# A change to a kernel

A Trainium2 kernel in Tile. Each change is traced through the code before it is run; then its result is given, and at the end why.

## The inputs

From the reference program:

~~~python
kernel_name = 'mk_decoder_postln_d2_seqx_r8_a44d4e'
~~~

The reference program's inputs, by name, type and shape:

~~~text
x: float32 [32, 128, 128]
ctx_1024: float32 [32, 128, 128]
mask_BxS2_bk0: bool [32, 128]
mask_Bx1xSxS2_ik1: int32 [32, 1, 128, 128]
L0_attn_Wk: float32 [128, 128]
L0_attn_Wv: float32 [128, 128]
L0_attn_Wr: float32 [128, 128]
L0_attn_Wo: float32 [128, 128]
L0_attn_spatial_decay: float32 [128]
L0_attn_spatial_first: float32 [128]
L0_attn_mix_k: float32 [128]
L0_attn_mix_v: float32 [128]
L0_attn_mix_r: float32 [128]
L0_xattn_sa_wq: float32 [128, 1024]
L0_xattn_sa_wk: float32 [128, 1024]
L0_xattn_sa_wv: float32 [128, 1024]
L0_xattn_sa_wo: float32 [1024, 128]
L0_xattn_sa_bo: float32 [128]
L0_xattn_ca_wq: float32 [128, 1024]
L0_xattn_ca_wk: float32 [128, 1024]
L0_xattn_ca_wv: float32 [128, 1024]
L0_xattn_ca_wo: float32 [1024, 128]
L0_xattn_ca_bo: float32 [128]
L0_xattn_ln1_g: float32 [128]
L0_xattn_ln1_b: float32 [128]
L0_xattn_ln2_g: float32 [128]
L0_xattn_ln2_b: float32 [128]
L0_xattn_ln3_g: float32 [128]
L0_xattn_ln3_b: float32 [128]
L0_xattn_fc1_w: float32 [128, 512]
L0_xattn_fc1_b: float32 [512]
L0_xattn_fc2_w: float32 [512, 128]
L0_xattn_fc2_b: float32 [128]
L0_ffn_norm_weight: float32 [128]
L0_ffn_gate_w: float32 [8, 128]
L0_ffn_w1: float32 [8, 256, 128]
L0_ffn_b1: float32 [8, 256]
L0_ffn_w2: float32 [8, 128, 256]
L0_ffn_b2: float32 [8, 128]
L1_attn_Wq: float32 [128, 128]
L1_attn_bq: float32 [128]
L1_attn_Wk: float32 [128, 128]
L1_attn_bk: float32 [128]
L1_attn_Wv: float32 [128, 128]
L1_attn_bv: float32 [128]
L1_attn_Wo: float32 [128, 128]
L1_attn_bo: float32 [128]
L1_xattn_Wq: float32 [128, 128]
L1_xattn_bq: float32 [128]
L1_xattn_Wk: float32 [128, 128]
L1_xattn_bk: float32 [128]
L1_xattn_Wv: float32 [128, 128]
L1_xattn_bv: float32 [128]
L1_xattn_Wo: float32 [128, 128]
L1_ffn_gate_w: float32 [8, 128]
L1_ffn_w1: float32 [8, 128, 448]
L1_ffn_w2: float32 [8, 448, 128]
L1_ffn_w3: float32 [8, 128, 448]
~~~

## The kernel

This version passes the check below. Parts that the changes do not touch are left out, as marked.

~~~python
from contextlib import ExitStack
import numpy as np
import concourse.bass as bass
import concourse.tile as tile
from concourse import mybir
from concourse.masks import make_identity
F32 = mybir.dt.float32
FR = mybir.dt.float32r
BF = mybir.dt.bfloat16
U8 = mybir.dt.uint8
I32 = mybir.dt.int32
AF = mybir.ActivationFunctionType
ALU = mybir.AluOpType
AX = mybir.AxisListType
PSUM = bass.MemoryType.PSUM
NEG = -3.4028234663852886e38
G = 4
GT = G * 128
SHIFT = {1: 0, 2: 0, 3: 4, 4: 0, 5: -24, 6: 8, 7: 0}
CUTS = 2
CAP = 40
W8 = 7
V9 = 5
BUFS = dict(big=5, v=8, qk=3, e=6, pt=4, xs=4, cs=5, xb=2, msk=2, res=2, x=4)
TAG = dict(y="x", rres="res", wstage="xs", sx="xs", sc="cs", mask0="msk", v="v", qk="qk", e="e", p="pt",
           o="big", sxb="xb", sres="res", ctx="res", fx="xs", fxb="v", fh="big", fres="res", x1="x", fres2="res", lt="res",
           mt="res", acc="xb", ct8="msk", mh="v", mres="res", parts="qk", stack="big", ob="v", ax="cs", at="pt", ar="pt",
           ap="e", ok="pt", ares="cs", oT="v", xwo="pt", mi="xb", m="msk", cx="xs", cc="v", xt="pt", xr="v", xp="e",
           xres="cs", pre="big", turn="xs", turnw="v", kT="xs", kh="x", kl="cs", hot="xs", d="big", w="e", hh="e", hl="qk",
           w2="pt", eo="big", kres="v", mx0="xs", mx1="cs", s0="msk", s1="xb", x="x")
BANKS = dict(mm=3, S=2, PT=2, PV=1)
BANK = dict(xT="PT", rproj="mm", rout="mm", vproj="PT", q="mm", k="mm", scores="S", pT="PT", pv="PV",
            oproj="mm", fc1="mm", fc2="S", logits="mm", logitsT="PT", cT="PT", hid="mm", outp="S", b2="PT", bank="PV",
            v9="mm", rope="mm", cross0="mm", cross1="S", mrow="PT", norm="PT", oT="S", aout="PT", one="mm", silu0="mm",
            silu1="S", xout="PT", turn="PT", turnw="PT", count="PT", disp0="S", disp1="mm", h1="mm", h3="S", h13="mm", eo="PT",
            eo0="PT", comb="mm")
L5 = dict(load=-2, pre=0, route=0, hid=4, outp=5, turn=5, post=6, done=7)
L6 = dict(pre=0, rope=2, v=3, part=5, spill=12, take=16, smax=19, mrow=19, mread=4, probs=29, values=30,
          norm=32, oproj=34, done=38)
L7 = dict(pre=1, one=2, v=3, part=4, spill=9, mask=13, take=13, probs=14, values=16, oproj=18, ln=22, done=24)
# ... lines 41 to 46 stand in the diff
        self.get = get
    def __getitem__(self, k):
        return self.get()[k]
class Net:
    def __init__(self, ctx, tc, a, ngroups):
        self.ctx, self.tc, self.nc, self.a, self.ng = ctx, tc, tc.nc, a, ngroups
        nc = self.nc
        self.cst = ctx.enter_context(tc.tile_pool(name="cst", bufs=1))
        self.wp = ctx.enter_context(tc.tile_pool(name="wp", bufs=1))
        self.ps = ctx.enter_context(tc.tile_pool(name="ps", bufs=1, space=PSUM))
        self.sm = ctx.enter_context(tc.tile_pool(name="sm", bufs=3))
        self.dp = ctx.enter_context(tc.tile_pool(name="dp", bufs=1, space=bass.MemoryType.DRAM))
        self.hand = {}
        self.pvz = self.dst = self.spare = self.spare2 = None
        self.wk = ctx.enter_context(tc.tile_pool(name="wk", bufs=1))
        self.ident = self.cst.tile([128, 128], F32, name="ident")
        make_identity(nc, self.ident)
        self.identb = self.cst.tile([128, 128], BF, name="identb")
        nc.gpsimd.tensor_copy(self.identb, self.ident)
        self.mhalf = self.cst.tile([128, G], F32, name="mhalf")
        nc.gpsimd.memset(self.mhalf, -0.5)
        self.rev = self.cst.tile([128, 8], F32, name="rev")
        nc.gpsimd.iota(self.rev, [[-1, 8]], base=8, channel_multiplier=0,
                       allow_small_or_imprecise_dtypes=True)
    def pst(self, use):
        tag = BANK[use]
        return self.ps.tile([128, 512], F32, name=tag, tag=tag, bufs=BANKS[tag])
    def t(self, use, shape=None, dt=F32, p=128):
        tag = TAG[use]
        return self.wk.tile([p] + (shape or [GT]), dt, name=tag, tag=tag, bufs=BUFS[tag])
    def tok(self, tag):
        return self.t(tag, [G, 128])
    def row(self, key, n=128, pool=None):
        t = (pool or self.cst).tile([128, n], F32, name="row_" + key)
        self.nc.sync.dma_start(out=t, in_=self.a[key].partition_broadcast(128))
        return t
    def col(self, key, n=1, pool=None):
        t = (pool or self.cst).tile([128, n], F32, name="col_" + key)
        self.nc.sync.dma_start(out=t, in_=self.a[key])
        return t
    def w8(self, dt=F32):
        return self.wp.tile([128, 2064], dt, name="w8", tag="w8", bufs=W8)
    def load(self, dst, key, lo=0):
        n = dst.shape[-1]
        self.nc.sync.dma_start(out=dst, in_=self.a[key][:, lo:lo + n])
        return dst
    def halves(self, st, hi, lo):
        self.nc.scalar.copy(hi, st)
        self.nc.gpsimd.tensor_tensor(lo, st, hi.bitcast(F32), ALU.subtract)
    def split_slab(self, key, lo=0, n=1024, t=None):
        if t is None:
            t = self.w8(FR)
        hi, lw = t[:, 0:n], t[:, n:2 * n]
        for c in range(0, n, 512):
            m = min(512, n - c)
            st = self.wp.tile([128, 512], F32, name="wst", tag="wst", bufs=1)[:, :m]
            self.nc.sync.dma_start(out=st, in_=self.a[key][:, lo + c:lo + c + m])
# ... lines 104 to 185 left out
    def rwkv_parts(self, g, done, cuts=1):
# ... lines 187 to 215 left out
        def proj(c):
            if c.start == 0:
                some("zb", "za", "sb", "sa")
            zb = st["zb"][:, c]
            nc.gpsimd.memset(zb[:, :, 0:1], 0.0)
            nc.gpsimd.memset(st["za"][:, c, 0:1], 0.0)
            for i in range(3):
                p = r3(self.pst("rproj"))[:, c]
                nc.tensor.matmul(out=p, lhsT=self.rw[:, i * 128:(i + 1) * 128], rhs=st[f"m{i}"][:, c],
                                 start=True, stop=True)
                if i == 0:
                    nc.scalar.activation(zb[:, :, 1:129], p, AF.Exp)
                    nc.scalar.activation(st["eku"][:, c], p, AF.Exp, bias=self.ru)
                elif i == 1:
                    nc.scalar.copy(st["v"][:, c], p)
                else:
                    nc.scalar.activation(st["er"][:, c], p, AF.Exp, scale=-1.0)
# ... lines 233 to 265 left out
        parts = (load, mix, proj, scan, ratio, out, post)
# ... lines 267 to 288 left out
    def xattn_units(self, g, getw, kv, done):
# ... lines 290 to 313 left out
        def proj(p):
            f = slice(p * 128, (p + 1) * 128)
            qp = self.pst("q")
            self.mm3(qp, w["wq"][0][:, f], w["wq"][1][:, f], st["xh"], st["xl"])
            qk = self.t("qk", [2, GT])
            qt, kt = qk[:, 0, :], qk[:, 1, :]
            nc.scalar.copy(qt, qp)
            kp = self.pst("k")
            self.mm3(kp, w["wk"][0][:, f], w["wk"][1][:, f], st["kh"], st["kl"])
            nc.vector.tensor_copy(kt, kp)
            st["q", p] = qt, kt
        def scores(p):
            qt, kt = st.pop(("q", p))
            msk = st["msk"]
            s = [self.pst("scores") for _ in range(2)]
            for b in range(G):
                t = slice(b * 128, (b + 1) * 128)
                for h in range(2):
                    r = slice(h * 64, h * 64 + 64)
                    nc.tensor.matmul(out=s[h][:, t], lhsT=qt[r, t], rhs=kt[r, t], start=True, stop=True)
            es = []
            for h in range(2):
                e = self.t("e")
                mx = self.sm.tile([128, G], F32, name="mx")
                nm = self.sm.tile([128, G], F32, name="nm")
                su = self.sm.tile([128, G], F32, name="su")
                ri = self.sm.tile([128, G], F32, name="ri")
                for b in range(G):
                    t = slice(b * 128, (b + 1) * 128)
                    nc.vector.tensor_tensor_reduce(e[:, t], s[h][:, t], msk[:, t], 1.0, NEG, ALU.add, ALU.max,
                                                   mx[:, b:b + 1])
                nc.gpsimd.tensor_scalar(nm, mx, -0.125, 0.0, ALU.mult, ALU.add)
                for b in range(G):
                    t = slice(b * 128, (b + 1) * 128)
                    nc.scalar.activation(e[:, t], e[:, t], AF.Exp, bias=nm[:, b:b + 1], scale=0.125,
                                         accum_out=su[:, b:b + 1])
                nc.vector.reciprocal(ri, su)
                e3 = e.rearrange("p (b j) -> p b j", j=128)
                nc.gpsimd.tensor_tensor(e3, e3, ri.unsqueeze(2).to_broadcast([128, G, 128]), ALU.mult)
                es.append(e)
            st["e", p] = es
        def values(p):
            es = st.pop(("e", p))
            pts = []
            for h in range(2):
                pt = self.pst("pT")
                for b in range(G):
                    t = slice(b * 128, (b + 1) * 128)
                    nc.tensor.transpose(pt[:, t], es[h][:, t], self.ident)
                ptt = self.t("p")
                if h == 0:
                    nc.scalar.copy(ptt, pt)
                else:
                    nc.vector.tensor_copy(ptt, pt)
                pts.append(ptt)
            st["pt", p] = pts
        def pv(p):
            pts = st.pop(("pt", p))
            o = self.pst("pv")
            for b in range(G):
                t = slice(b * 128, (b + 1) * 128)
                for h in range(2):
                    c = (p % 4) * 128 + h * 64
                    nc.tensor.matmul(out=o[h * 64:h * 64 + 64, t], lhsT=st["v"][p // 4, b][:, c:c + 64],
                                     rhs=pts[h][:, t], start=True, stop=True)
            if p % 4 == 0:
                st["ot", p // 4] = self.t("o", [4, GT])
            ot = st["ot", p // 4][:, p % 4, :]
            if p % 2 == 0:
                nc.scalar.copy(ot, o)
            else:
                nc.vector.tensor_copy(ot, o)
        def again():
            st["x"] = self.getx(g)
        def bias():
            x = st.pop("x")
            st["xb"] = self.tok("sxb")
            nc.gpsimd.tensor_tensor(st["xb"], x, w["bo"].unsqueeze(1).to_broadcast([128, G, 128]), ALU.add)
        def oproj():
            o = self.pst("oproj").rearrange("p (b d) -> p b d", d=128)
            for b in range(G):
                for p in range(8):
                    nc.tensor.matmul(out=o[:, b, :], lhsT=st["ot", p // 4][:, p % 4, b * 128:(b + 1) * 128],
                                     rhs=w["wo"][:, p * 128:(p + 1) * 128], start=p == 0, stop=p == 7)
            res = self.tok("sres")
            nc.vector.tensor_tensor(res, o, st["xb"], ALU.add)
# ... lines 400 to 407 stand in the diff
                    u.append((LAG["v0"] + b // 2, lambda b=b: vproj(0, b)))
            if p < 4:
                u.append((LAG["v1"], lambda b=p: vproj(1, b)))
            if p == 5:
                u += [(LAG["pv"], again), (LAG["pv"] + 1, bias)]
            if p == 7:
                u += [(LAG["oproj"], oproj), (LAG["oproj"] + 1, lambda: done(st["ln"]()))]
            units.append(u)
        return units
    def ctx_load(self, g):
        t = self.t("ctx")
        self.nc.sync.dma_start(out=t, in_=self.a["ctxT"][:, g * GT:(g + 1) * GT])
        return t
    def fc_w(self):
        w = {"gb": (self.row("ln3_g"), self.row("ln3_b"))}
        self.wx = self.w8(FR)
        w["f1"] = self.split_slab("fc1_w", 0, 512, self.wx)
        w["f2"] = self.load(self.w8()[:, 0:512] if self.spare2 is None else self.spare2, "fc2_w")
        w["b1"] = self.col("fc1_b", 4)
        w["b2"] = self.row("fc2_b")
        return w
    def fc_parts(self, g, getw, done):
        nc = self.nc
        w = Later(getw)
        st = {}
        def load():
            st["x"] = self.getx(g)
        def pre():
            x = st["x"]
            st["xh"], st["xl"] = self.split(self.xT_ps(x), "fx")
            xb = self.tok("fxb")
            nc.gpsimd.tensor_tensor(xb, x, w["b2"].unsqueeze(1).to_broadcast([128, G, 128]), ALU.add)
            st["xb"] = xb
        def fc1(f):
            c = slice(f * 128, (f + 1) * 128)
            hp = self.pst("fc1")
            self.mm3(hp, w["f1"][0][:, c], w["f1"][1][:, c], st["xh"], st["xl"])
            if f == 0:
                st["h"] = self.t("fh", [4, GT])
            nc.scalar.activation(st["h"][:, f, :], hp, AF.Gelu, bias=w["b1"][:, f:f + 1])
        def fc2():
            o = self.pst("fc2").rearrange("p (b d) -> p b d", d=128)
            for b in range(G):
                for f in range(4):
                    nc.tensor.matmul(out=o[:, b, :], lhsT=st["h"][:, f, b * 128:(b + 1) * 128],
                                     rhs=w["f2"][:, f * 128:(f + 1) * 128], start=f == 0, stop=f == 3)
            res = self.tok("fres")
            nc.vector.tensor_tensor(res, o, st["xb"], ALU.add)
            st["ln"] = self.ln(res, 1e-5, w["gb"])
            st["x1"] = self.tok("x1")
            nc.sync.dma_start(out=st["x1"], in_=self.x1[g])
        def post():
            res = self.tok("fres2")
            nc.vector.tensor_tensor(res, st["ln"](), st["x1"], ALU.add)
            st["ln"] = self.ln(res, 1e-5)
        return [load, pre] + [lambda f=f: (fc1(f), fc1(f + 1)) for f in (0, 2)] + [fc2, post,
                                                                                         lambda: done(st["ln"]())]
# ... lines 465 to 692 left out
    def att_units(self, g, getw, done):
# ... lines 694 to 734 left out
        def smax(j):
            b, pq = j // 2, j % 2
            s = cross(j, 0)
            if j == 0:
                st["mx"] = sm.tile([128, 2, 2, 8, 2], F32, name="amx", bufs=3)
            for par in range(2):
                nc.vector.reduce_max(st["mx"][:, b // 2, par, pq * 4:pq * 4 + 4, b % 2],
                                     s[par].rearrange("p (k j) -> p k j", j=128), AX.X)
        def mrow(h):
            tp = self.pst("mrow")
            nc.tensor.transpose(tp[0:32, 0:128], st["mx"][:, h].rearrange("p a q b -> p (a q b)"), self.ident)
            p = sm.tile([32, 2, 128], BF, name="m2", bufs=2)
            nc.scalar.activation(p[:, 0, :], tp[0:32, 0:128], AF.Copy, scale=-1.0)
            nc.vector.scalar_tensor_tensor(p[:, 1, :], tp[0:32, 0:128], -1.0, p[:, 0, :], ALU.mult, ALU.subtract)
            st["m", h] = p
        def mwrite(h):
            d = self.dp.tile([2, 32, 128], BF, name="d_m", tag="d_m", bufs=4)
            nc.sync.dma_start(out=d.rearrange("a r i -> r a i"), in_=st.pop(("m", h)))
            st["m", h] = d
        def mread(h):
            d = st.pop(("m", h))
            for par in range(2):
                nc.sync.dma_start(out=st["s", h][par * 64 + 48:par * 64 + 50, :, 0, :],
                                  in_=d[:, par * 16:par * 16 + 16, :].rearrange("a (q b) i -> a q (b i)", b=2))
        def probs(j):
            s = cross(j, 1)
            st["p", j] = []
            for par in range(2):
                p = self.t("ap")
                nc.scalar.activation(p, s[par], AF.Exp, scale=8 ** -0.5)
                st["p", j].append(p)
        def values(j):
            st["ob", j // 2] = self.values9(j, st["v", j // 2], st.pop(("p", j)), st.get(("ob", j // 2)))
        def norm(b):
            ob = st.pop(("ob", b))
            tp = self.pst("norm")
            for s in range(4):
                nc.tensor.transpose(tp[:, s * 128:(s + 1) * 128], ob[:, s * 128:(s + 1) * 128], self.ident)
            tv = tp.rearrange("p (h c) -> p h c", c=32)
            r = sm.tile([128, 16], F32, name="ar")
            nc.vector.reciprocal(r, tv[:, :, 8])
            if b == 0:
                st["ok"] = self.t("ok", [G, 16, 8])
            nc.vector.tensor_tensor(st["ok"][:, b], tv[:, :, 0:8], r.unsqueeze(2).to_broadcast([128, 16, 8]), ALU.mult)
        def again():
            st["x"] = self.getx(g)
        def bias():
            st["res"] = self.tok("ares")
            nc.gpsimd.tensor_tensor(st["res"], st.pop("x"), bc(w["bo"]), ALU.add)
        def oproj():
            tp = self.pst("oT")
            for b in range(G):
                nc.tensor.transpose(tp[:, b * 128:(b + 1) * 128], st["ok"][:, b].rearrange("p h d -> p (h d)"),
                                    self.ident)
            oT = self.t("oT")
            nc.scalar.copy(oT, tp)
            o = self.pst("aout").rearrange("p (b d) -> p b d", d=128)
            for b in range(G):
                nc.tensor.matmul(out=o[:, b, :], lhsT=oT[:, b * 128:(b + 1) * 128], rhs=w["wo"],
                                 start=True, stop=True)
            res = st.pop("res")
            nc.vector.tensor_tensor(res, o, res, ALU.add)
            st["ln"] = self.ln(res, 1e-5, act=True)
# ... lines 798 to 805 stand in the diff
                for i in range(2):
                    u += [(L6["rope"] + 4 * i, lambda i=i: rope(i, 0)), (L6["rope"] + 2 + 4 * i, lambda i=i: rope(i, 1)),
                          (L6["part"] + 4 * i, lambda i=i: part(i))]
            if j % 4 == 0:
                u.append((L6["take"], lambda h=h: take(h)))
            if j % 4 == 3:
                m = L6["mrow"]
                u += [(m, lambda h=h: mrow(h)), (m + 2, lambda h=h: mwrite(h)), (m + L6["mread"], lambda h=h: mread(h))]
            if odd:
                u.append((L6["norm"], lambda b=j // 2: norm(b)))
            if j == 5:
                u += [(L6["norm"] - 2, again), (L6["norm"], bias)]
            if j == 7:
                o = L6["oproj"]
                u += [(o, oproj), (L6["done"], lambda: done(st["ln"](), nc.scalar))]
            units.append([p if len(p) > 2 else (*p, -p[0]) for p in u])
        return units
    def xat_w(self):
        w = {}
        if not hasattr(self, "wx"):
            self.wx = self.w8(FR)
        w["w"] = self.split_slab("x1_w", 0, 384, self.wx[:, 1024:1792])
        w["wo"] = self.load(self.t("xwo"), "x1_wo")
        self.nc.gpsimd.tensor_scalar(w["wo"], w["wo"], 0.5 * 8 ** -0.5, 0.0, ALU.mult, ALU.add)
        w["bv"] = (self.w9 if hasattr(self, "w9") else self.pad9())[:, 640:768]
        self.nc.sync.dma_start(out=w["bv"], in_=self.a["x1_bv"].partition_broadcast(128))
        w["b"] = self.col("x1_b", 2)
        return w
    def xat_units(self, g, getw, done):
        nc = self.nc
        w = Later(getw)
        st = {}
        b3 = lambda t: t.rearrange("p (b s) -> p b s", s=128)
        def load():
            st["x"] = self.getx(g)
            st["c"] = self.ctx_load(g)
        def mload():
            st["mi"] = self.t("mi", [G, 128], I32)
            nc.sync.dma_start(out=st["mi"], in_=self.a["mask1"][:, g * G:(g + 1) * G, :])
        def mask():
            st["m"] = self.t("m", [G, 128], BF)
            nc.vector.tensor_scalar(st["m"], st.pop("mi"), 0.0, -1e9, ALU.is_equal, ALU.mult)
        def pre():
            st["xh"], st["xl"] = self.split(self.xT_ps(st.pop("x")), "cx")
            st["kh"], st["kl"] = self.split(st.pop("c"), "cc")
        def one(i, xh, xl):
            f = slice(i * 128, i * 128 + 128)
            qp = self.pst("one")
            self.mm3(qp, w["w"][0][:, f], w["w"][1][:, f], xh, xl)
            t1 = self.t("xt")
            nc.scalar.activation(t1, qp, AF.Identity, bias=w["b"][:, i:i + 1])
            st["t", i] = t1
        def part(i):
            if i == 0:
                st["p"] = self.parts()
            self.parts3(st.pop(("t", i)), [st["p"][:, a, i, :] for a in range(3)], self.t("xr"), i == 1)
        def spill():
            st["d"] = self.spill(g + self.ng, st.pop("p"))
        def take(h):
            st["s", h] = self.stack(st["d"], h)
        def vproj(b):
            st["v", b] = self.v9proj(g + self.ng, b, st["kh"], st["kl"], w["w"][0][:, 256:384], w["w"][1][:, 256:384],
                                     w["bv"])
        def probs(j):
            b, pq = j // 2, j % 2
            t = slice(b % 2 * 128, b % 2 * 128 + 128)
            s = [self.pst("silu1" if j % 2 else "silu0") for _ in range(2)]
            for par in range(2):
                nc.tensor.matmul(out=s[par], lhsT=self.identb,
                                 rhs=st["m"][:, b, :].unsqueeze(1).to_broadcast([128, 4, 128]), start=True, stop=False)
            for k in range(4):
                for par in range(2):
                    r = slice(par * 64, par * 64 + 64)
                    nc.tensor.matmul(out=s[par][:, k * 128:(k + 1) * 128], lhsT=st["s", b // 2][r, pq * 4 + k, 1, t],
                                     rhs=st["s", b // 2][r, pq * 4 + k, 0, t], start=False, stop=k == 3)
            ps = []
            for par in range(2):
                p = self.t("xp")
                nc.scalar.activation(p, s[par], AF.Tanh, scale=0.5 * 8 ** -0.5)
                nc.vector.scalar_tensor_tensor(p, p, 1.0, s[par], ALU.add, ALU.mult)
                ps.append(p)
            st["p", j] = ps
        def values(j):
            st["ob", j // 2] = self.values9(j, st["v", j // 2], st.pop(("p", j)), st.get(("ob", j // 2)))
        def oproj(b):
            ob = st.pop(("ob", b))
            if b == 0:
                st["op"] = self.pst("xout").rearrange("p (b d) -> p b d", d=128)
            for s in range(4):
                nc.tensor.matmul(out=st["op"][:, b, :], lhsT=ob[:, s * 128:(s + 1) * 128],
                                 rhs=w["wo"][:, s * 128:(s + 1) * 128], start=s == 0, stop=s == 3)
            if b == G - 2:
                st["x"] = self.getx(g)
            if b == G - 1:
                res = self.tok("xres")
                nc.vector.tensor_tensor(res, st["op"], st["x"], ALU.add)
# ... lines 902 to 908 stand in the diff
                for i in range(2):
                    u += [(L7["one"] + 2 * i, lambda i=i: one(i, *((st["kh"], st["kl"]) if i else (st["xh"], st["xl"])))),
                          (L7["part"] + 2 * i, lambda i=i: part(i))]
            if j % 4 == 0:
                u.append((L7["take"], lambda h=j // 4: take(h)))
            if j % 2:
                u.append((L7["oproj"], lambda b=j // 2: oproj(b)))
            if j == 7:
                u += [(L7["ln"], lambda: st.update(y=st["ln"]())), (L7["done"], lambda: done(st["y"]))]
            units.append([p if len(p) > 2 else (*p, -p[0]) for p in u])
        return units
    def cap_w(self):
        nc = self.nc
        w = {}
        w["g"] = self.gate_w("m1_gate")
        w["w2"] = self.dp.tile([4, 128, 2, 1024], F32, name="d_w2")
        w["d13"] = self.dp.tile([7, 128, 2, 1024], F32, name="d_w13")
        w["tri"] = self.cst.tile([128, 128], BF, name="tri")
        nc.sync.dma_start(out=w["tri"], in_=self.a["tri"])
        w["slot"] = self.cst.tile([128, 8, CAP], F32, name="slot")
        nc.gpsimd.iota(w["slot"], [[0, 8], [1, CAP]], base=1, channel_multiplier=0,
                       allow_small_or_imprecise_dtypes=True)
        w["w13"] = []
        return w
    def presplit(self, key, i, d):
        nc = self.nc
        t = self.t("pre", [2, 1024], FR)
        for c in range(0, 1024, 512):
            st = self.wp.tile([128, 512], F32, name="wst", tag="wst", bufs=1)
            nc.sync.dma_start(out=st, in_=self.a[key][:, i * 1024 + c:i * 1024 + c + 512])
            self.halves(st, t[:, 0, c:c + 512], t[:, 1, c:c + 512])
        nc.gpsimd.dma_start(out=d[i], in_=t.bitcast(F32))
    def cap_w13(self, w, i):
        t = self.w8(FR)[:, 0:2048].rearrange("p (z c) -> p z c", z=2)
        self.nc.sync.dma_start(out=t.bitcast(F32), in_=w["d13"][i])
        w["w13"].append((t[:, 0, :], t[:, 1, :]))
    def turn(self, c, use):
        nc = self.nc
        tp = self.pst(use)
        for k in range(3):
            n = min(3, 8 - 3 * k) * CAP
            nc.tensor.transpose(tp[0:n, k * 128:k * 128 + 128], c[:, k * 3 * CAP:k * 3 * CAP + n], self.ident)
        t = self.t(use, [384])
        nc.scalar.copy(t[0:3 * CAP, 0:256], tp[0:3 * CAP, 0:256])
        nc.vector.tensor_copy(t[0:2 * CAP, 256:384], tp[0:2 * CAP, 256:384])
        return t
    def cap_sg(self, sg, getw, done):
        nc, sm = self.nc, self.sm
        w = Later(getw)
        st = {}
        NB = 2 * G
        e8 = lambda t: t.unsqueeze(2).to_broadcast([128, NB, 8])
        def load(i):
            st["x", i] = self.getx(2 * sg + i)
        def pre(i):
            x = st.pop(("x", i))
            st["T", i] = self.split(self.xT_ps(x), "kT")
            xf = x.rearrange("p b d -> p (b d)")
# ... lines 967 to 1074 left out
            i, b = bb // G, bb % G
            if b == 0:
                st["res", i] = self.tok("kres")
            es = self.turn(st["eo"][i][:, b].rearrange("p e c -> p (e c)"), "turn")
            ct = st.pop(("ct", bb))
            o = self.pst("comb")
            for k in range(3):
                n = min(3 * CAP, 8 * CAP - k * 3 * CAP)
                nc.tensor.matmul(out=o[:, 0:128], lhsT=ct[0:n, k * 128:k * 128 + 128],
                                 rhs=es[0:n, k * 128:k * 128 + 128], start=k == 0, stop=k == 2)
            nc.vector.tensor_tensor(st["res", i][:, b, :], o[:, 0:128], st["x", i][:, b, :], ALU.add)
            if b == G - 1:
                st["ln", i] = self.ln(st.pop(("res", i)), 1e-5)
        def post(i):
            done(2 * sg + i, st.pop(("ln", i))())
        return dict(load=load, pre=pre, logit=logit, route=route, dispatch=dispatch, weigh=weigh, hid=hid, w2load=w2load,
                    outp=outp, combine=combine, post=post)
    def cap_units(self, nsg, getw, done):
        D = L8["start"]
        P = [dict(self.cap_sg(sg, getw, done), first=sg == 0) for sg in range(nsg)]
        units = [[] for _ in range(9 * nsg + 1)]
        def mixed(sg):
            new, old = (P[k] if 0 <= k < nsg else None for k in (sg, sg - 1))
            for b in range(2 * G):
                if new:
                    new["dispatch"](b)
                if old:
                    if b == 1:
                        old["outp"](7)
                    if b >= 2:
                        old["combine"](b - 2)
                    if b == G + 3:
                        old["post"](0)
            if old:
                for b in (2 * G - 2, 2 * G - 1):
                    old["combine"](b)
                old["post"](1)
        def expert(p, e):
            p["w2load"](e)
            p["hid"](e, (0, 1))
            if e:
                p["outp"](e - 1)
            p["hid"](e, (2, 3))
            for b in (((2 * e - 8, 2 * e - 7) if e > 3 else ()) if p["first"] else (e,)):
                p["weigh"](b)
        for sg in range(nsg + 1):
            u = units[9 * sg]
            u.append((D, lambda sg=sg: mixed(sg)))
            if sg < nsg:
                p = P[sg]
                for i in range(2):
                    u += [(i, lambda p=p, i=i: p["load"](i)), (i + L8["pre"], lambda p=p, i=i: p["pre"](i)),
                          (i + L8["logit"], lambda p=p, i=i: p["logit"](i)),
                          (D + i + L8["load"], lambda p=p, i=i: p["load"](i))]
                u.append((L8["route"], p["route"]))
                u += [(D + 1 + e, lambda p=p, e=e: expert(p, e)) for e in range(8)]
        return units
# ... lines 1132 to 1137 stand in the diff
        R = range(ngroups)
        w = {}
        on = lambda k: first <= k < last
        put = lambda k, g: lambda x, queue=None: n.putx(g, x, k == last - 1, queue)
        get = lambda k: lambda: w[k]
        n.stage = [0] * ngroups
        n.src = [a["xtok"][:, g * G:(g + 1) * G, :] for g in R]
        n.x1 = [a["x0tok"][:, g * G:(g + 1) * G, :] for g in R] if first else [None] * ngroups
        make = {1: lambda: n.xattn_w("sa", 1), 2: lambda: n.xattn_w("ca", 2), 3: n.fc_w,
                4: n.moe_w, 5: n.att_w, 6: n.xat_w, 7: n.cap_w}
        items = []
        def load(k):
            if on(k) and k not in w:
                w[k] = make[k]()
        def place(us, at, step=1):
            for i, u in enumerate(us):
                for lag, f, *rank in u:
                    items.append((at + (i + lag) * step, rank[0] if rank else lag, f))
        def ahead(at, f):
            if at < 0:
                f()
            else:
                items.append((at, 0, f))
        N = 8 * ngroups
        first_unit = {}
        at = 0
        for k in range(1, 8):
            if on(k):
                first_unit[k] = at = max(at + SHIFT[k], 0)
                at += {3: 0 if on(4) else N + 8, 7: 0}.get(k, N)
        if on(0):
            n.rwkv_setup()
            for g, r in enumerate(n.rwkv_parts(g, put(0, g), 1 if g or not on(1) else CUTS) for g in R):
                if g and on(1):
                    place([r], 8 * g - 8)
                else:
                    pipeline((t, 0, f) for t, f in r)
        if on(1):
            load(1)
            for g in R:
                place(n.xattn_units(g, get(1), False, put(1, g)), first_unit[1] + 8 * g)
        if on(2):
            ahead(first_unit[2] - AHEAD[2], lambda: load(2))
            for g in R:
                place(n.xattn_units(g, get(2), True, put(2, g)), first_unit[2] + 8 * g)
        if on(3):
            u = first_unit[3]
            FCS = [FC[k] for k in ("load", "pre", "fc1", "fc1", "fc2", "post", "done")]
            ahead(u - AHEAD[3], lambda: load(3))
            for g in R:
                for i, f in zip(FCS, n.fc_parts(g, get(3), put(3, g))):
                    place([[(0, f)]], max(u + 8 * g + i, 0) if on(2) else u + 8 * g + i + 11)
        if on(4):
            u = first_unit[4]
            ahead(u - AHEAD[4], lambda: load(4))
            ahead(u + 2, lambda: w[4].update(w2=n.load(n.w8()[:, 0:2048], "moe_w2")))
            for g in R:
                place(n.moe_units(g, get(4), put(4, g)), u + 8 * g)
        if on(5):
            u = first_unit[5]
            ahead(u - AHEAD[5], lambda: load(5))
            for g in R:
                place(n.att_units(g, get(5), put(5, g)), u + 8 * g)
        if on(6):
            u = first_unit[6]
            ahead(u - AHEAD[6], lambda: load(6))
            for g in R:
                place(n.xat_units(g, get(6), put(6, g)), u + 8 * g)
        if on(7):
            u = first_unit[7]
            ahead(u - AHEAD[7], lambda: load(7))
            for i in range(11):
                k, j, d = ("m1_w2", i, "w2") if i < 4 else ("m1_w13", i - 4, "d13")
                ahead(u - AHEAD[7] + 3 * i, lambda k=k, j=j, d=d: n.presplit(k, j, w[7][d]))
# ... lines 1212 to 1218 stand in the diff
    pairs = lambda w: c(w.reshape(8, 128, 128).transpose(1, 0, 2).reshape(128, 1024))
    d = {
        "xtok": c(i["x"].transpose(1, 0, 2)),
        "xT": c(i["x"].transpose(2, 0, 1).reshape(128, 4096)),
        "ctxT": c(i["ctx_1024"].transpose(2, 0, 1).reshape(128, 4096)),
        "mask0": c(i["mask_BxS2_bk0"].reshape(4096)),
        "rwkv_w": c(np.concatenate([i["L0_attn_" + n].T for n in ("Wk", "Wv", "Wr", "Wo")], axis=1)),
        "rwkv_v": c(np.stack([i["L0_attn_" + n] for n in
                              ("mix_k", "mix_v", "mix_r", "spatial_decay", "spatial_first")], axis=1)),
    }
    for n in ("sa", "ca"):
        for k in ("wq", "wk", "wv"):
            d[f"{n}_{k}"] = c(i[f"L0_xattn_{n}_{k}"])
        d[f"{n}_wo"] = pairs(i[f"L0_xattn_{n}_wo"])
        d[f"{n}_bo"] = c(i[f"L0_xattn_{n}_bo"])
    for n in ("ln1_g", "ln1_b", "ln2_g", "ln2_b", "ln3_g", "ln3_b"):
        d[n] = c(i["L0_xattn_" + n])
    d["fc1_w"] = c(i["L0_xattn_fc1_w"])
    d["fc2_w"] = c(i["L0_xattn_fc2_w"].reshape(4, 128, 128).transpose(1, 0, 2).reshape(128, 512))
    d["fc1_b"] = c(i["L0_xattn_fc1_b"].reshape(4, 128).T)
    d["fc2_b"] = c(i["L0_xattn_fc2_b"])
    d["moe_w1"] = c(i["L0_ffn_w1"].transpose(2, 0, 1).reshape(128, 2048))
    d["moe_w2"] = c(i["L0_ffn_w2"].reshape(8, 128, 2, 128).transpose(3, 0, 2, 1).reshape(128, 2048))
    d["moe_b1"] = c(i["L0_ffn_b1"].reshape(16, 128).T)
    d["moe_b2"] = c(i["L0_ffn_b2"])
    d["moe_nw"] = c(i["L0_ffn_norm_weight"].reshape(128, 1))
    d["moe_gate"] = c(i["L0_ffn_gate_w"].T)
    order = np.array([(2 * q + r) * 8 + k for k in range(8) for r in range(2) for q in range(8)])
    partner = np.array([o + 4 if o % 8 < 4 else o - 4 for o in order])
    w = [i["L1_attn_Wq"], i["L1_attn_Wk"]]
    d["a1_w"] = c(np.concatenate([w[0][:, order], w[0][:, partner], w[1][:, order], w[1][:, partner],
                                  i["L1_attn_Wv"]], axis=1))
    b = [i["L1_attn_bq"], i["L1_attn_bk"]]
    d["a1_b"] = c(np.stack([b[0][order], b[0][partner], b[1][order], b[1][partner]], axis=1))
    d["a1_bv"] = c(i["L1_attn_bv"])
    d["a1_bo"] = c(i["L1_attn_bo"])
    heads = np.array([2 * (pq * 4 + k) + par for pq in range(2) for par in range(2) for k in range(4)])
    rows = (heads[:, None] * 8 + np.arange(8)).reshape(128)
    d["a1_wo"] = c(i["L1_attn_Wo"][rows])
    inv = (np.float32(1.0) / np.power(np.float32(10000.0), np.arange(0, 8, 2, dtype=f) / np.float32(8))).astype(f)
    ang = np.arange(128, dtype=f)[None, :] * inv[order % 4][:, None]
    d["a1_cos"] = c(np.cos(ang).astype(f))
    d["a1_sin"] = c((np.sin(ang) * np.where(order % 8 < 4, -1, 1).astype(f)[:, None]).astype(f))
    import ml_dtypes
    pad = np.zeros((16, 2, 8, 2, GT), ml_dtypes.bfloat16)
    pad[:2, :, :, 1] = 1
    d["pad_bf"] = pad
    d["x1_w"] = c(np.concatenate([i["L1_xattn_Wq"].T[:, order], i["L1_xattn_Wk"].T[:, order], i["L1_xattn_Wv"].T], axis=1))
    d["x1_b"] = c(np.stack([i["L1_xattn_bq"][order], i["L1_xattn_bk"][order]], axis=1))
    d["x1_bv"] = c(i["L1_xattn_bv"])
    wo = np.zeros((4, 4, 32, 128), f)
    wo[:, :, :8] = i["L1_xattn_Wo"].T[rows].reshape(4, 4, 8, 128)
    d["x1_wo"] = c(wo.reshape(4, 128, 128).transpose(1, 0, 2).reshape(128, 512))
    d["mask1"] = c(i["mask_Bx1xSxS2_ik1"][:, 0].transpose(2, 0, 1))
    d["m1_gate"] = c(i["L1_ffn_gate_w"].T)
    w1, w3, w2 = (i["L1_ffn_" + n] for n in ("w1", "w3", "w2"))
    d["m1_w13"] = c(np.concatenate([w1[:, :, :384], w1[:, :, 384:], w3[:, :, 384:], w3[:, :, :384]], axis=2)
# ... lines 1276 to 1281 left out
def kernel(**inputs):
# ... lines 1283 to 1286 left out
    for name, v in prep({k: np.asarray(v) for k, v in inputs.items()}).items():
# ... lines 1288 to 1294 left out
~~~

## The check

Each version is built for the chip and then run in the instruction-level simulator with its race detector on. The run must end, and the outputs must be finite and agree with the reference within bounds. A version can fail by a data race, a semaphore race, a deadlock, NaN or inf, wrong values, a read of memory that it has not written, or a refusal by the build. The simulator fills memory that was never written with NaN and refuses most reads of bytes that still belong to an earlier tile. Tile gives a tile its slot at its first write; tiles of one tag take their slots in the order in which the code first writes them, while other ready work may be reordered; a deadlock over slots is found when the kernel is built.

## Change 1, to the kernel above

~~~diff
--- before.py
+++ after.py
@@ -41,6 +41,8 @@
 L8 = dict(pre=3, logit=4, route=8, load=7, start=11)
 FC = dict(load=-11, pre=-10, fc1=-8, fc2=-7, post=-6, done=-5)
 AHEAD = {2: 8, 3: 32, 4: 24, 5: 20, 6: 40, 7: 164}
+ROWS, COLS = 1000, 2000
+ORDERED = 8
 LAG = dict(pre=1, proj=2, v0=1, v1=6, scores=3, values=5, pv=6, oproj=7)
 class Later:
     def __init__(self, get):
@@ -400,8 +402,8 @@
             st["ln"] = self.ln(res, 1e-5, w["gb"])
         units = []
         for p in range(8):
-            u = [(LAG["proj"], lambda p=p: proj(p)), (LAG["scores"], lambda p=p: scores(p)),
-                 (LAG["values"], lambda p=p: values(p)), (LAG["pv"], lambda p=p: pv(p))]
+            u = [(LAG["proj"], lambda p=p: proj(p)), (LAG["scores"], lambda p=p: scores(p), ROWS),
+                 (LAG["values"], lambda p=p: values(p)), (LAG["pv"], lambda p=p: pv(p), COLS)]
             if p == 0:
                 u += [(0, load), (LAG["pre"], pre)]
                 for b in range(G):
@@ -798,8 +800,8 @@
         units = []
         for j in range(8):
             h, odd = j // 4, j % 2
-            u = [(L6["smax"], lambda j=j: smax(j)), (L6["probs"], lambda j=j: probs(j), 2),
-                 (L6["values"], lambda j=j: values(j), 1)]
+            u = [(L6["smax"], lambda j=j: smax(j), ROWS + 1), (L6["probs"], lambda j=j: probs(j), ROWS + 2),
+                 (L6["values"], lambda j=j: values(j), COLS)]
             if j == 0:
                 u += [(0, load), (L6["pre"], pre), (L6["spill"], spill)]
                 u += [(L6["v"] + 2 * b, lambda b=b: vproj(b)) for b in range(G)]
@@ -902,7 +904,7 @@
                 st["ln"] = self.ln(res, 1e-5)
         units = []
         for j in range(8):
-            u = [(L7["probs"], lambda j=j: probs(j), 2), (L7["values"], lambda j=j: values(j), 1)]
+            u = [(L7["probs"], lambda j=j: probs(j), ROWS), (L7["values"], lambda j=j: values(j), COLS)]
             if j == 0:
                 u += [(0, load), (L7["pre"], pre), (L7["spill"], spill), (L7["mask"] - 2, mload), (L7["mask"], mask)]
                 u += [(L7["v"] + b, lambda b=b: vproj(b)) for b in range(G)]
@@ -1132,6 +1134,10 @@
 def pipeline(items):
     for _, _, f in sorted(items, key=lambda z: (round(z[0], 3), z[1])):
         f()
+def in_order(tc, items, until):
+    with tc.manual_schedule(engines={mybir.EngineType.PE}):
+        pipeline(z for z in items if round(z[0], 3) < until)
+    pipeline(z for z in items if round(z[0], 3) >= until)
 def build(tc, a, ngroups=8, first=0, last=8):
     with ExitStack() as ctx:
         n = Net(ctx, tc, a, ngroups)
@@ -1212,7 +1218,7 @@
             for k in range(7):
                 ahead((u - 30 + 4 * k if k < 4 else u - 3 if k == 4 else u + 10 + k) if on(6) else -1, lambda k=k: n.cap_w13(w[7], k))
             place(n.cap_units(max(ngroups // 2, 1), get(7), lambda g, x: put(7, g)(x)), u)
-        pipeline(items)
+        in_order(tc, items, first_unit[5] + ORDERED if on(5) else 1e9)
 def prep(i):
     c = np.ascontiguousarray
     f = np.float32
~~~

### Trace

1. The diff, hunk by hunk.
 - New constants ROWS=1000, COLS=2000, ORDERED=8.
 - `xattn_units`: `scores` gets rank 1000 and `pv` rank 2000 (tags qk, e, p, o; banks S and PV).
 - `att_units`: `smax` gets rank 1001, `probs` 1002, `values` 2000 (tile `amx`, tag e, S and mm banks).
 - `xat_units`: `probs` goes from rank 2 to 1000, `values` from 1 to 2000 (tag e, banks mm).
 - New `in_order`: items with time below `until` are written under `manual_schedule` for PE, the rest as before.
 - `build` calls it with `first_unit[5] + 8`.

2. What a rank does. `place` appends `(at + (i + lag) * step, rank[0] if rank else lag, f)`, and `pipeline` sorts by `(round(z[0], 3), z[1])`. A rank only orders items of equal time, and equal keys keep insertion order because Python's sort is stable. The xattn tuples without a rank use +lag. The att and xat tuples without a rank become `(*p, -p[0])`, a negative rank. Three-element tuples unpack correctly in all three builders.

3. xattn order. Does `scores` or `pv` now come after a same-time consumer?
 - proj(0) is at 2, scores(0) at 3, values(0) at 5, pv(0) at 6. A middle trip is p=4: 6, 7, 9, 10. The last is p=7: 9, 10, 12, 13, with `oproj` at 14.
 - All of these links cross at least one time step.
 - vproj(1,b) lands at 6 to 9 and pv(4) at 10. vproj(0,b) lands at 1 and 2, before pv(0).
 - `bias` is at 5+7=12, before 14. No producer is overtaken.

4. xattn slots. Does the new order hold more tiles than `BUFS` has, now that PE is kept in written order?
 - Tag e, 6 slots: at time T, values(T-5) at rank 5 reads its pair before scores(T-3) at rank 1000 makes one. The peak is 4, where it was 6.
 - Tag qk, 3 slots: proj(T-2) makes one while the tile of T-3 waits for scores, so 2 are live.
 - Tag pt, 4 slots: values(T-5) makes two while two from T-6 await pv at rank 2000, giving exactly 4.
 - Bank PV has one slot, but `pv` evacuates its tile inside the same item.
 - Tag big, 5 slots: two per group. At T=14 `oproj` of the old group at rank 7 now precedes pv(0) of the next at 2000, so pressure falls.
 The xattn loops show no cycle. Other pt users in the MoE part are left out.

5. `in_order` itself. The two generators split at a strict threshold and together cover every item once. Every item of the first part has an earlier time than every item of the second, so the overall written order equals one full sort. With stage 5 absent, 1e9 puts all in the first part. The interior of `manual_schedule` is not printed, and nothing is decided on it here.

6. xat order. probs(j) is at j+13 and values(j) at j+16, oproj for odd j at j+18.
 - The mask is written at 13 with rank -13, before probs(0) at 13 with rank 1000. `take` for h=0 is at 13 with rank -13, also before.
 - For j=4, `take` is at 17 with rank -13 and probs(4) at 17 with rank 1000. For j=7 they are 20, 23 and 25.
 Every producer stays ahead.

7. Tag e where stages 5 and 6 overlap. Stage 6 starts 64+8=72 after stage 5, so its probs(0) is at 85. Stage 5's last probs is at 63+29=92. Stage 5 pairs live one step, and stage 6 pairs live three steps (13 to 16). Before, values came first in each step. Now both probs precede both values, so written-order demand exceeds the 6 slots. Is that a certain deadlock? These times lie beyond `first_unit[5]+8`, so PE is not held in written order. The older values need only earlier probs and can go first. The body of `values9` is left out, so a cycle is not shown. Correction on the count: stage 6 alone already carried three pairs after its probs in the passing order, so pressure was present before as well. This remains a suspicion.

8. att order, h=0, group 0.
 - smax(0), (1), (2), (3) are at 19, 20, 21, 22, all rank 1001.
 - For j=3 the code runs `u += [(m, lambda h=h: mrow(h)), ...` with m=`L6["mrow"]`=19, so mrow(0) is at 3+19=22 with rank -19.
 - Before the change, smax(3) had rank -19 too and stood first in `u`, so the stable sort wrote it before mrow(0).
 - Now the keys are (22, -19) for mrow(0) and (22, 1001) for smax(3). mrow(0) is written first.

9. What mrow(0) reads. It transposes `st["mx"][:, h].rearrange("p a q b -> p (a q b)")`, all 2×8×2=32 columns.
 - The writes go to `[:, b // 2, par, pq * 4:pq * 4 + 4, b % 2]`.
 - smax(0): b=0, pq=0, q 0:4, last index 0. smax(1): q 4:8, index 0. smax(2): b=1, q 0:4, index 1. smax(3): q 4:8, index 1.
 - Three calls have written 24 columns. Eight (4 for each par) have no writer before the transpose.
 - The tile comes from `sm.tile(..., name="amx", bufs=3)`, with no memset, and group 0 takes it for the first time. Its slot exists through smax(0), so the missing columns are bytes this tile never wrote.

10. Can scheduling put smax(3) first? The dependency is built from written order, so the later write is ordered after the read. The transpose therefore reads the unwritten columns on every schedule. For h=1, j=7 repeats it: mrow(1) at 26 with rank -19, smax(7) at 26 with rank 1001. The read itself is the first fault. Any NaN would only spread afterwards through the identity matmul, `m2`, the DRAM rows and the softmax shift.

11. The remaining att links. mwrite is at mrow+2 and mread at mrow+4, and probs(0) is at 29, after mread(0) at 26. norm for j=1 is at 33 with rank -32, and values(1) is at 31. Those hold.

12. Forecast. The certain fault is mrow reading eight columns of `amx` before smax(3) writes them. The slot pressure of step 7 is possible only. The build has no evident ground to stop, so the simulator should meet a read of unwritten memory first.

Verdict before the run: it reads memory that it has not written, or goes out of bounds (chance of passing: 4 in 100).

### Result

The version produced NaN or inf.

~~~text
NonfiniteError: PT_16181 has 1024 nan elements, 25%
~~~

## Trying a fix

Steps 8 to 10 found it. `PT_16181` fits the bank of `mrow`: its transpose fills 32 rows by 128, or 4096 values, and the eight unwritten `amx` columns give 8 x 128 = 1024 nan, 25%. `mrow` must follow `smax` in its time step; moving `mrow` keeps `smax` at `ROWS + 1`.

~~~diff
--- before.py
+++ after.py
@@ -813,5 +813,6 @@
             if j % 4 == 3:
                 m = L6["mrow"]
-                u += [(m, lambda h=h: mrow(h)), (m + 2, lambda h=h: mwrite(h)), (m + L6["mread"], lambda h=h: mread(h))]
+                u += [(m, lambda h=h: mrow(h), ROWS + 1), (m + 2, lambda h=h: mwrite(h)),
+                      (m + L6["mread"], lambda h=h: mread(h))]
             if odd:
                 u.append((L6["norm"], lambda b=j // 2: norm(b)))
~~~

With equal time and rank, the stable sort keeps `smax` of j=3 and j=7 ahead of `mrow` in its own unit, so all 32 columns are written first. `mwrite` and `mread` stay two and four steps later. The new risk is the order of PT tiles, two slots, with `xout` holding one; `mrow` empties its own at once. The build already accepted the slot order of tag e. A hidden race remains possible. Chance of passing: 88 in 100.

The patched version passed the check.

The run confirms that the unit's stable order, `smax` before `mrow` at rank `ROWS + 1`, removes the NaN for both halves; the patched version was not run on a chip. The patch cures the fault and keeps every new rank. "with `xout` holding one" is false: the last `mrow` comes 82 after `first_unit[5]`, the first `xout` 91. No other printed place needs mending.

## Why change 1 failed

The deciding rule comes from the code's sort key, equal times ordered by rank and equal ranks by insertion, and from Tile taking dependencies from written order. Before the change, equal ranks of -19 and the place of `smax` in `u` protected the read.

A chip (not run) would also transpose bytes left in SBUF. Those would serve as softmax shifts, which cancel if moderate but can overflow or underflow the `Exp`, so the harm is real.

The trace in hindsight. Steps 8 and 9 decided it, but the failure surfaced as NaN, not as a refused read.

Step 10's "The read itself is the first fault" holds for the cause but not for the report: the NaN passed through the transpose, whose output is what the message names. Step 12's "the simulator should meet a read of unwritten memory first" is false: the check reported that non-finite output.

Step 1 names only "banks mm" for the `probs` of `xat_units`. That is incomplete: odd j takes `silu1`, which is bank S.

Step 7's slot doubt is settled: the patched version keeps these ranks and passes. Steps 6 and 7 misread `L7["probs"]`, which is 14: probs(j) is at j+14, so probs(0) is at 14, probs(4) at 18 and probs(7) at 21, and stage 6's first probs comes 86 after `first_unit[5]`, not 85. Stage 6 pairs live two steps, not three, so step 7's correction, "stage 6 alone already carried three pairs", is false: it carried two. In written order the overlap demanded 6 `e` tiles before and demands 10 now, of which stage 6 alone demands 6. Step 7 leaned on the left-out `values9`; step 5 left `manual_schedule` open, and the patched version passes with it.

To carry over. When a change gives some same-time items a new sort rank, list every item at that time whose place relative to them changes, whether rank or insertion order had set it, and check that each last producer (here `smax(3)`) is still written before its reader.
